# A change to a kernel

A Trainium2 kernel in raw Bass. Each change is traced through the code before it is run; then its result is given, and at the end why.

## The inputs

The reference program's inputs, by name, type and shape:

~~~text
x: float32 [16, 100, 256]
ctx_768: float32 [16, 361, 192]
mask_BxS2_bf1: bool [16, 361]
L0_attn_Wqkv: float32 [768, 256]
L0_attn_bqkv: float32 [768]
L0_attn_Wr: float32 [257, 16]
L0_attn_br: float32 [257]
L0_xattn_W_Q: float32 [256, 256]
L0_xattn_W_K: float32 [192, 256]
L0_xattn_W_V: float32 [192, 256]
L0_xattn_W_O: float32 [256, 256]
L0_xattn_ln_lat_g: float32 [256]
L0_xattn_ln_lat_b: float32 [256]
L0_xattn_ln_in_g: float32 [192]
L0_xattn_ln_in_b: float32 [192]
L0_ffn_U1: float32 [256, 64]
L0_ffn_V1: float32 [64, 1024]
L0_ffn_b1: float32 [1024]
L0_ffn_U2: float32 [1024, 64]
L0_ffn_V2: float32 [64, 256]
L0_ffn_b2: float32 [256]
L1_attn_qkv_w: float32 [768, 256]
L1_attn_qkv_b: float32 [768]
L1_attn_out_w: float32 [256, 256]
L1_attn_out_b: float32 [256]
L1_xattn_Wq: float32 [256, 256]
L1_xattn_Wk: float32 [192, 256]
L1_xattn_Wv: float32 [192, 256]
L1_xattn_Wo: float32 [256, 256]
L1_ffn_router_w: float32 [8, 256]
L1_ffn_router_b: float32 [8]
L1_ffn_w_up: float32 [8, 512, 256]
L1_ffn_w_down: float32 [8, 256, 512]
L1_ffn_shared_w_up: float32 [1, 512, 256]
L1_ffn_shared_w_down: float32 [1, 256, 512]
~~~

## The kernel

This version passes the check below. Parts that the changes do not touch are left out, as marked.

~~~python
from contextlib import ExitStack
import concourse.bass as bass
from concourse import mybir
from concourse.alu_op_type import AluOpType as ALU
ACT = mybir.ActivationFunctionType
AX = mybir.AxisListType.X
F32, BF16, U8 = mybir.dt.float32, mybir.dt.bfloat16, mybir.dt.uint8
F32R = mybir.dt.float32r
B, T, D = 16, 100, 256
S, DC = 361, 192
G = 4
GT = G * T
C = D // 128
CK = DC // 2
JT = [(0, 128), (128, 128), (256, S - 256)]
# ... lines 16 to 21 left out
HALO = 28
BIG = 3.3895313892515355e38
EPS = 1e-5
PIECES = [0, 0, 1, 0, 2, 1]
WPIECES = [0, 1, 0, 2, 0, 1]
NSTACK = 16 * len(PIECES)
WSLOTS = 3
LAG = 3
USES = {
    "pk0": dict(X0=1, S0=4, P1=3, X1=1, C1=1 + 9, X2=1, F2=1, X3=1, S3=4, P4=2, X4=1, C4=1 + 6, X5=1, M5=1),
    "pk1": dict(X0=1, S0=4, P1=4, X1=1, C1=1 + 12, X2=1, X3=1, S3=4, P4=3, X4=1, C4=1 + 9, X5=1, M5=E),
    "pa": dict(S0=7 + 32, C1=32, F2=4, S3=16, C4=64, M5=2 + 4),
    "pb": dict(S0=6 + 16, C1=24, F2=8, S3=16, C4=48, M5=NE * FC),
    "po": dict(S0=4, C1=4, F2=1, S3=4, C4=4),
    "ps": dict(S0=4, C1=12, S3=12, C4=12, M5=1),
    "pv": dict(S0=16, C1=8, S3=16, C4=16),
}
DEPTH = {"pa": 2, "pb": 2, "pk0": 1, "pk1": 1, "po": 1, "ps": 1}
def nth(ring, phase, i):
    before = 0
    for name, uses in USES[ring].items():
        if name == phase:
            assert i < uses, (ring, phase, i)
            return before + i + 1
        before += uses
    raise KeyError(phase)
S0_STEPS = {(h, s): [(n, 0)] for h in range(4) for s, n in enumerate(("content", "rows"))}
S0_STEPS[1, 1] += [("out", 0)]
S0_STEPS[3, 1] += [("norm", 0)]
S3_STEPS = {(h, 0): [("rows", 0)] for h in range(4)}
for h in range(1, 4):
    S3_STEPS[h, 0] += [("out", h - 1)]
S3_STEPS[2, 1] = [("q", 0)]
S3_STEPS[3, 1] = [("norm", 0)]
C1_STEPS = {
    (0, 0): [("turn", 0), ("head", 0)], (0, 1): [("keys", 0), ("head", 1), ("stats", 0)],
    (0, 2): [("keys", 1), ("head", 2), ("head", 3)], (0, 3): [("keysb", 0), ("cz", 0), ("values", 0)],
    (1, 0): [("head", 0), ("out", 0), ("head", 1)], (1, 1): [("head", 2), ("out", 1), ("head", 3)],
    (1, 2): [("out", 2), ("values", 1), ("q", 0)], (1, 3): [("values", 2), ("norm", 0)],
}
# ... lines 62 to 72 stand in the diff
C4_STEPS[3, 3] += [("norm", 0)]
S0_LAST = {(1, 1): [("turn", 0)], (2, 0): [("keys", 0)], (2, 1): [("keys", 1), ("values", 0)],
           (3, 0): [("values", 1)], (3, 1): [("values", 2), ("keysb", 0)]}
S3_LAST = {(0, 0): [("keys", 0)], (0, 1): [("keys", 1), ("split", 0)], (1, 0): [("split", 1), ("values", 0)],
           (1, 1): [("values", 1)], (2, 0): [("values", 2)]}
class Self:
    heads, scale, hgs, keys, tiles, lead = 16, 0.25, 4, T, [(0, T)], 2
    def __init__(self, phase, relative, steps, last, then):
        self.p, self.relative, self.steps, self.last, self.then = phase, relative, steps, last, then
class Cross:
    keys, tiles, relative, last = S, JT, False, {}
    def __init__(self, phase, pre, heads, scale, masked, lead, steps):
# ... lines 85 to 91 stand in the diff
    for name, i in L.steps.get((hg, slot), []):
        if name in ("turn", "keys", "split", "values", "keysb", "mask"):
            found += [(name, i, L, b + 1)] if b + 1 < G else []
        elif name in ("stats", "cz", "q"):
            found += [(name, i, L, b + 2)] if b + 2 < G else []
        elif name in ("out", "norm"):
            found += [(name, i, L, b - 1)] if b > 0 else []
        else:
            ahead = 3 if name == "content" else L.lead
            bb, hh = divmod(b * L.hgs + hg + ahead, L.hgs)
            if bb < G:
                found += [(name, 4 * hh + i if name == "head" else hh, L, bb)]
    if b == G - 1:
        found += [(name, i, L.then, 0) for name, i in L.last.get((hg, slot), [])]
    return found
def decoder(nc, a, out):
    with ExitStack() as ctx:
        def sb(name, shape, dt=F32):
            return ctx.enter_context(nc.sbuf_tensor(name, shape, dt))
        def sb_both(name, shape):
            with nc.sbuf_tensor(name, shape, F32) as plain:
                pass
            return plain, sb(name + "_r", shape, F32R)
        def sem(name):
            return ctx.enter_context(nc.semaphore(name))
        wqkv = {0: sb("wqkv0", [128, C, 3 * D]), 3: sb("wqkv3", [128, C, 3 * D])}
        bqk = {0: sb("bqk0", [128, 4]), 3: sb("bqk3", [128, 4])}
        bv = {0: sb("bv0", [T, D]), 3: sb("bv3", [T, D])}
        wq = {1: sb("wq1", [128, C, D]), 4: sb("wq4", [128, C, D])}
        wk = {1: sb("wk1", [CK, 2, D]), 4: sb("wk4", [CK, 2, D])}
        wv = {1: sb("wv1", [CK, 2, D]), 4: sb("wv4", [CK, 2, D])}
        wo = {1: sb("wo1", [128, C, D]), 3: sb("wo3", [128, C, D]), 4: sb("wo4", [128, C, D])}
        bo3 = sb("bo3", [T, D])
        lat_gb = sb("lat_gb", [128, 4])
        in_gb = sb("in_gb", [CK, 4])
        u1, v1 = sb("u1", [128, C, 128]), sb("v1", [128, FF])
        u2, v2 = sb("u2", [128, FF // 128, 128]), sb("v2", [128, D])
        b1c, one64 = sb("b1c", [128, FF // 128]), sb("one64", [128, 1])
        rw, rb = sb("rw", [128, C, E]), sb("rb", [T, E])
        rank8 = sb("rank8", [T, E])
# ... lines 132 to 160 left out
        bn6, bn6_cx = sb("bn6", [128, 4, 6]), sb("bn6_cx", [128, 3, 6])
        mv = sb("mv", [128, 4, 3, 2])
# ... lines 163 to 191 left out
        cx = region(42496, 128, [2, 3, DC], F32)
# ... lines 193 to 217 left out
        w_ffn, w_self3, w_cross4, w_router = sem("w_ffn"), sem("w_self3"), sem("w_cross4"), sem("w_router")
        made = sem("made")
        x_in, y_out = sem("x_in"), sem("y_out")
        group_sems = []
        def gsem(name):
            s = sem(name)
            group_sems.append(s)
            return s
        full = {r: gsem(f"{r}_full") for r in DEPTH}
        done = {r: gsem(f"{r}_done") for r in DEPTH}
        pv_done = gsem("pv_done")
        cx_in = [gsem("cx_in0"), gsem("cx_in1")]
        cT_in = [gsem("cT_in0"), gsem("cT_in1")]
        pieces_out, qstack_in = gsem("pieces_out"), gsem("qstack_in")
        half_in = [gsem(f"half_in{i}") for i in range(2 * WSLOTS)]
        down_used = gsem("down_used")
        half_hi, half_lo = gsem("half_hi"), gsem("half_lo")
        x_hi, x_lo = gsem("x_hi"), gsem("x_lo")
        hid_hi_made = gsem("hid_hi_made")
        hid_lo_made = gsem("hid_lo_made")
        pieces_made = gsem("pieces_made")
        q_high, q_mid = gsem("q_high"), gsem("q_mid")
        q_rest = gsem("q_rest")
        k0_made, k0_out, k0_in = gsem("k0_made"), gsem("k0_out"), gsem("k0_in")
        k_high, k_mid = gsem("k_high"), gsem("k_mid")
        k_split = gsem("k_split")
        k_out, k4_in = gsem("k_out"), [gsem("k4_in0"), gsem("k4_in1")]
        q4_in = [gsem("q4_in0"), gsem("q4_in1")]
        kTb_made = gsem("kTb_made")
        qbdb_made = gsem("qbdb_made")
        qbd_made = gsem("qbd_made")
        dshift_made = gsem("dshift_made")
        var_made = gsem("var_made")
        rstd_made = gsem("rstd_made")
        ln_done = gsem("ln_done")
        z_made = gsem("z_made")
        cz_made = gsem("cz_made")
        bias_made = gsem("bias_made")
        gated = gsem("gated")
        logit_made, exp_made = gsem("logit_made"), gsem("exp_made")
        comb_made = gsem("comb_made")
# ... lines 259 to 265 stand in the diff
        ASK = {k: i for i, k in enumerate(asked)}
        QBD = {"C1": 0, "S3": 4}
        QBDB = {"C1": 0, "S3": 8, "C4": 16}
        KTB = {"C1": 0, "S3": 4}
        def hg_of(L, b, hg):
            return {"S0": 0, "C1": 16, "S3": 24, "C4": 40}[L.p] + b * L.hgs + hg
        s0_fills = [("content", 0), ("content", 1), ("content", 2), ("rows", 0), ("rows", 1)]
        for u in range(4 * G):
            s0_fills += [("content", u + 3)] if u + 3 < 4 * G else []
            s0_fills += [("rows", u + 2)] if u + 2 < 4 * G else []
        def pa_content(b, hg):
            return nth("pa", "S0", 7 + s0_fills.index(("content", 4 * b + hg)))
        def pa_max(L, b, i):
            if L.p == "S0":
                return nth("pa", "S0", 7 + s0_fills.index(("rows", 4 * b + i)))
            return nth("pa", L.p, b * (4 if L.p == "S3" else L.heads) + i)
        def pb_exp(L, b, hg, jt):
            n = len(L.tiles)
            return nth("pb", L.p, (6 if L.p == "S0" else 0) + (b * L.hgs + hg) * n + jt)
        def q_fill(L, c):
            if isinstance(L, Self):
                return "pk0", nth("pk0", L.p, c)
            ring = ("pk0", "pk1")[c]
            return ring, nth(ring, L.p, 0)
        def half(k):
            return experts[:, k // 2 % WSLOTS, k % 2 * 1024:(k % 2 + 1) * 1024]
        def wait_half_used(engine, k):
            e = k // 2
            if k % 2:
                engine.wait_ge(down_used, e + 1)
            else:
                engine.wait_ge(full["pb"], nth("pb", "M5", e * FC + FC - 1))
        def half_parts(k):
            return wh_slots[k // 2 % WSLOTS][:, k % 2, :], experts_r[:, k // 2 % WSLOTS, k % 2 * 1024:(k % 2 + 1) * 1024]
        def kv_fill(L, b, ring, i):
            per = USES[ring][L.pre]
            if b == 0:
                return nth(ring, L.pre, i)
            return nth(ring, L.p, 1 + (b - 1) * per + i)
        with nc.Block() as block:
            @block.sync
# ... lines 307 to 317 left out
            def _(act):
# ... lines 319 to 334 left out
                act.dma_start(rowmask[:], a["mask"].rearrange("b s -> (b s)").partition_broadcast(T)).then_inc(w_cross4, 16)
# ... lines 336 to 372 left out
        with nc.Fori(0, B // G, 1) as g:
            with nc.Block() as block:
                @block.sync
                def _(sync):
# ... lines 377 to 389 left out
                    for b in range(G):
                        if b < 2:
                            sync.wait_ge(full["pa"], nth("pa", "S0", 6))
# ... lines 393 to 396 left out
                        sync.dma_start(cx[:, b % 2, 0:2, :], src[0:256, :].rearrange("(j p) d -> p j d", p=128)).then_inc(cx_in[b % 2], 16)
                        sync.dma_start(cx[0:S - 256, b % 2, 2, :], src[256:S, :]).then_inc(cx_in[b % 2], 16)
# ... lines 399 to 404 left out
                    for b in range(G):
# ... lines 406 to 410 left out
                        if b > 1:
                            sync.wait_ge(full["pb"], pb_exp(CROSS4, b - 2, 3, 2))
# ... lines 413 to 422 left out
                        if b < 2:
                            sync.wait_ge(full["pk1"], kv_fill(CROSS4, b, "pk1", 2))
                            load_cT(b + 2)
                    sync.wait_ge(full["pb"], pb_exp(CROSS4, G - 1, 3, 2))
# ... lines 427 to 431 left out
                    for b in range(G):
                        sync.wait_ge(ln_done, LN["M5"] + b + 1)
                        sync.dma_start(out[bass.ds(g * G + b, 1)].rearrange("a t d -> (a t) d"), x[:, b, :]).then_inc(y_out, 16)
                @block.tensor
                def _(pe):
# ... lines 437 to 466 left out
                    def positions():
                        pe.wait_ge(qstack_in, 16 * len(PIECES))
                        pe.wait_ge(pool_step, 1)
                        for k in range(13):
                            ring = "pa" if k % 2 == 0 else "pb"
                            n = nth(ring, "S0", k // 2)
# ... lines 473 to 478 left out
                    def turn(L, b):
                        s = b % 2
                        pe.wait_ge(cz_made, b + 1)
                        for c, ring in enumerate(("pk0", "pk1")):
                            n = kv_fill(L, b, ring, 0)
                            p = claim(ring, n)
                            for j, (j0, J) in enumerate(JT):
                                last = nc.tensor.transpose(p[0:CK, j0:j0 + J], cx[0:J, s, j, c * CK:(c + 1) * CK], ident[0:J, 0:J])
                            last.then_inc(full[ring], 1)
                    def wait_context(L, b):
                        if L is CROSS1:
# ... lines 490 to 494 left out
                    def keys(L, b, i):
                        wk_l = wk[1] if L is CROSS1 else wk[4]
                        if i == 0:
                            wait_context(L, b)
                        n = kv_fill(L, b, "pk0", (1 if L is CROSS1 else 0) + i)
# ... lines 500 to 503 left out
                    def values(L, b, i):
                        wv_l = wv[1] if L is CROSS1 else wv[4]
                        n = kv_fill(L, b, "pk1", (1 if L is CROSS1 else 0) + i)
                        p = claim("pk1", n)
                        j0, J = JT[i]
                        for k in range(2):
                            last = mm(p[0:J, 0:D], cT[:, b % 2, k, j0:j0 + J], wv_l[:, k, :], start=(k == 0), stop=(k == 1))
# ... lines 511 to 537 left out
                    def head(L, b, h):
                        if L is CROSS4:
# ... lines 540 to 545 left out
                    def exp_scores(L, b, hg, j):
# ... lines 547 to 549 left out
                        j0, J = L.tiles[j]
                        p = claim("pb", pb_exp(L, b, hg, j))[0:J, 0:4 * T]
                        if L.relative:
                            mm(p, ident[0:T, 0:T], s0[:, s, 4 * hg:4 * hg + 4, :].rearrange("p h t -> p (h t)"), start=True, stop=False)
                        elif L is CROSS4:
# ... lines 555 to 560 left out
                            mm(p, negones[:, 0:J], dshift[:, d % 4, :], start=True, stop=True)
                            for u in range(4):
                                h = 4 * hg + u
                                last = mm(p[:, u * T:(u + 1) * T], k4stack[0:NSTACK, s, h, j0:j0 + J], q4stack[0:NSTACK, h, b * T:(b + 1) * T],
# ... lines 565 to 567 left out
                        else:
                            chunk = 4 * hg // (L.heads // C)
                            k = kT[:, chunk, b * T:(b + 1) * T] if isinstance(L, Self) else kxT[:, s, chunk, j0:j0 + J]
# ... lines 571 to 575 left out
                        mm(p, negones[:, 0:J], dshift[:, d % 4, :], start=False, stop=True).then_inc(full["pb"], 1)
                    def times_v(L, b, hg):
# ... lines 578 to 588 left out
                        for j, (j0, J) in enumerate(L.tiles):
                            pe.wait_ge(done["pb"], pb_exp(L, b, hg, j))
                            for u in range(4):
# ... lines 592 to 594 left out
                                else:
                                    v = vx[0:J, b % 2, j, 32 * h:32 * h + 32]
                                last = mm(p[32 * u:32 * u + 32, hg * T:(hg + 1) * T], v, pT[0:J, slot, j, u * T:(u + 1) * T],
                                          start=(j == 0), stop=(j == last_tile), skip_group_check=True)
                        if L is CROSS1:
                            for j, (j0, J) in enumerate(L.tiles):
                                for u in range(4):
                                    last = mm(p[32 * u:32 * u + 32, (2 + hg) * T:(3 + hg) * T], ones32[0:J, :], pT[0:J, slot, j, u * T:(u + 1) * T],
                                              start=(j == 0), stop=(j == last_tile), skip_group_check=True)
                        last.then_inc(pv_done, 1)
                    def epilogue(L, li, b, part):
# ... lines 606 to 613 left out
                        elif L.relative:
                            return
                        elif part == 1:
# ... lines 617 to 627 left out
                    def steps_beside(L, li, b, hg, slot):
                        for name, i, M, bb in beside(L, b, hg, slot):
                            if name == "turn":
                                turn(M, bb)
                            elif name == "keys":
                                keys(M, bb, i)
                            elif name == "values":
                                values(M, bb, i)
                            elif name == "content":
                                content(bb, i)
                            elif name == "rows":
                                rows(M, bb, i)
                            elif name == "head":
                                head(M, bb, i)
                            elif name == "out":
                                epilogue(M, li, bb, i)
                    def attention(L, li):
# ... lines 645 to 654 left out
                        for u in range(G * L.hgs):
                            b, hg = divmod(u, L.hgs)
# ... lines 657 to 659 left out
                            if u > 0:
                                times_v(L, (u - 1) // L.hgs, (u - 1) % L.hgs)
                            steps_beside(L, li, b, hg, len(L.tiles))
                        times_v(L, G - 1, L.hgs - 1)
# ... lines 664 to 672 left out
                    self_project(0, SELF0)
                    positions()
                    pe.wait_ge(w_cross1, 96)
                    attention(SELF0, 0)
                    transpose_x("X1", z, z_made, [b + 1 for b in range(G)])
# ... lines 678 to 682 left out
                    transpose_x("X2", x, ln_done, [LN["C1"] + b + 1 for b in range(G)])
# ... lines 684 to 704 left out
                    transpose_x("X3", x, ln_done, [LN["F2"] + b + 1 for b in range(G)])
# ... lines 706 to 708 left out
                    transpose_x("X4", x, ln_done, [LN["S3"] + b + 1 for b in range(G)])
                    wait_xT("X4")
                    for i in range(C):
                        project_T(*q_fill(CROSS4, i), wq[4], 128 * i)
                    attention(CROSS4, 4)
                    pe.wait_ge(w_router, 48)
                    transpose_x("X5", x, ln_done, [LN["C4"] + b + 1 for b in range(G)])
# ... lines 716 to 773 left out
                def _(act):
# ... lines 775 to 779 left out
                    def project_q(L):
                        for c in range(C):
                            ring, n = q_fill(L, c)
                            act.wait_ge(full[ring], n)
                            if L is CROSS4:
                                fn(pieces[:, 0, c, :], bank(ring, n)[:, 0:GT], ACT.Copy).then_inc(q_high, 1)
                            fn(qT[:, c, :], bank(ring, n)[:, 0:GT], ACT.Copy).then_inc(done[ring], 1)
                        if L is CROSS4:
# ... lines 788 to 795 left out
                    def steps_beside(L, b, hg, slot):
                        for name, i, M, bb in beside(L, b, hg, slot):
# ... lines 798 to 801 left out
                            elif name == "keys" and M is CROSS4:
# ... lines 803 to 807 left out
                            elif name == "split":
                                act.wait_ge(done["pk0"], kv_fill(M, bb, "pk0", i))
                                fn(k_low[:, 0, i, :], k_rest[:, i, :], ACT.Copy).then_inc(k_mid, 1)
                            elif name == "keys":
                                n = kv_fill(M, bb, "pk0", (1 if M is CROSS1 else 0) + i)
                                act.wait_ge(full["pk0"], n)
                                fn(kxT[:, bb % 2, i, :], bank("pk0", n)[:, 0:S], ACT.Copy).then_inc(done["pk0"], 1)
                    def attention(L):
                        for u in range(G * L.hgs):
                            b, hg = divmod(u, L.hgs)
# ... lines 818 to 820 left out
                            for j, (j0, J) in enumerate(L.tiles):
                                n = pb_exp(L, b, hg, j)
                                act.wait_ge(full["pb"], n)
                                src, dst = bank("pb", n)[0:J, 0:4 * T], pT[0:J, d % 3, j, :]
                                scale = 1.0 if L.relative else L.scale
                                if L is CROSS4:
                                    if hg == 0 and j == 0:
                                        act.wait_ge(bias_made, 3 * b + 3)
                                    fn(dst, src, ACT.Exp, bias=colbias[0:J, b % 2, j:j + 1], scale=scale).then_inc(done["pb"], 1)
# ... lines 830 to 836 left out
                    def heads_out(L, b):
                        act.wait_ge(pv_done, hg_of(L, b, L.hgs - 1) + 1)
# ... lines 839 to 846 left out
                    self_project(0, SELF0)
                    for k in range(1, 13, 2):
                        n = nth("pb", "S0", k // 2)
# ... lines 850 to 852 left out
                    attention(SELF0)
# ... lines 854 to 874 left out
                    project_q(CROSS4)
                    attention(CROSS4)
# ... lines 877 to 906 left out
                def _(pool):
                    steps = [0]
                    def block_diagonal(L, b):
                        per = L.heads // C
                        m = mask16 if per == 8 else mask32
                        for c in range(C):
                            dst = qbd[:, b % 2, c * per * T:(c + 1) * per * T].rearrange("p (h t) -> p h t", h=per)
                            q = qT[:, c, b * T:(b + 1) * T].unsqueeze(1).broadcast_to([128, per, T])
                            ins = nc.gpsimd.tensor_tensor(dst, q, m[:].unsqueeze(2).broadcast_to([128, per, T]), ALU.mult)
                        ins.then_inc(qbd_made, 1)
                    def diagonal_shifts(L, b, hg):
                        d = hg_of(L, b, hg)
                        if d >= 4:
                            for_L, bb, hh = owner(d - 4)
                            pool.wait_ge(full["pb"], pb_exp(for_L, bb, hh, len(for_L.tiles) - 1))
                        pool.wait_ge(done["pa"], pa_max(L, b, 4 * hg + 3 if isinstance(L, Cross) else hg))
                        dst = dshift[:, d % 4, :].rearrange("p (h t) -> p h t", h=4)
                        i3 = ident[0:T, 0:T].unsqueeze(1).broadcast_to([T, 4, T])
                        m = shift[:, b % 2, 4 * hg:4 * hg + 4].unsqueeze(2).broadcast_to([T, 4, T])
                        nc.gpsimd.tensor_tensor(dst, i3, m, ALU.mult).then_inc(dshift_made, 1)
                    def owner(d):
                        for L in (SELF0, CROSS1, SELF3, CROSS4):
                            d0 = hg_of(L, 0, 0)
                            if d0 <= d < d0 + G * L.hgs:
                                return L, (d - d0) // L.hgs, (d - d0) % L.hgs
                    def inverse_std(what, b):
                        r = ASK[(what, b)]
                        P, n = (128, 3) if what == "cx" else (T, 1)
                        pool.wait_ge(var_made, r + 1)
                        nc.gpsimd.tensor_scalar(vare[0:P, r % 4, 0:n], mv[0:P, r % 4, 0:n, 1], EPS, None, ALU.add).then_inc(pool_step, 1)
                        steps[0] += 1
                        pool.wait_ge(pool_step, steps[0])
                        nc.gpsimd.tensor_tensor(rstd[0:P, r % 4, 0:n], vare[0:P, r % 4, 0:n], neghalf[0:P, 0:n], ALU.pow).then_inc(rstd_made, 1)
                    def attention(L):
                        ph = L.p
                        for c in range(C):
                            ring, n = q_fill(L, c)
                            pool.wait_ge(done[ring], n)
                        if L in (CROSS1, SELF3):
                            block_diagonal(L, 0)
                        for hg in range(L.lead):
# ... lines 948 to 958 stand in the diff
                            if L is CROSS1 and hg == 0 and b + 2 < G:
                                inverse_std("cx", b + 2)
                            if L is CROSS1 and b > 0 and hg == L.hgs - 1:
                                inverse_std(ph, b - 1)
                            if L in (CROSS1, SELF3) and hg == 0 and b + 1 < G:
                                if b > 0:
                                    pool.wait_ge(full["pb"], pb_exp(L, b - 1, L.hgs - 1, len(L.tiles) - 1))
                                block_diagonal(L, b + 1)
                        if L is not SELF0:
                            inverse_std(ph, G - 1)
                    pool.memset(qstack[NSTACK:NSTACK + 3], 1.0).then_inc(pool_step, 1)
                    steps[0] += 1
                    pool.wait_ge(pool_step, 1)
                    pool.wait_ge(w_const, 128)
                    attention(SELF0)
                    for what, b in (("z", 2), ("S0", 3), ("z", 3)):
                        inverse_std(what, b)
                    attention(CROSS1)
                    pool.wait_ge(pv_done, hg_of(CROSS1, G - 1, 1) + 1)
                    pool.memset(vx[:], 1.0).then_inc(vx_ones, 1)
                    for b in range(G):
                        inverse_std("F2", b)
                    attention(SELF3)
                    attention(CROSS4)
                    for k in range(2 * NE):
                        pool.wait_ge(half_hi, k + 1)
                        nc.gpsimd.tensor_tensor(half_parts(k)[1], half(k), half_parts(k)[0].bitcast(F32), ALU.subtract).then_inc(half_lo, 1)
                    for b in range(G):
                        inverse_std("M5", b)
                @block.vector
                def _(dve):
                    v = nc.vector
                    steps = [0]
                    def then(ins):
                        ins.then_inc(dve_step, 1)
                        steps[0] += 1
                        dve.wait_ge(dve_step, steps[0])
                    def copy_xT(ph):
                        n = nth("pk1", ph, 0)
                        dve.wait_ge(full["pk1"], n)
                        v.tensor_copy(xT[:, 1, :], bank("pk1", n)[:, 0:GT]).then_inc(done["pk1"], 1)
                    def moments(src, what, b):
                        r = ASK[(what, b)]
                        then(v.bn_stats(bn6[0:T, r % 4, :], src))
                        v.bn_aggr(mv[0:T, r % 4, 0, :], bn6[0:T, r % 4, :]).then_inc(var_made, 1)
                    def normalised(dst, src, what, b, signal):
                        r = ASK[(what, b)]
                        dve.wait_ge(rstd_made, r + 1)
                        v.tensor_scalar(dst, src, mv[0:T, r % 4, 0, 0:1], rstd[0:T, r % 4, 0:1], ALU.subtract, ALU.mult).then_inc(signal, 1)
                    def split(src, last_copy, dst, made):
                        dve.wait_ge(done["pk0"], last_copy)
                        then(v.tensor_copy(dst[:, 0], src[:]))
                        then(v.tensor_tensor(rest[:], src[:], dst[:, 0], ALU.subtract))
                        then(v.tensor_copy(dst[:, 1], rest[:]))
                        v.tensor_tensor(dst[:, 2], rest[:], dst[:, 1], ALU.subtract).then_inc(made, 1)
                        dve.wait_ge(made, 1)
                    def add_x(src, b, ring_n=None, ring="ps", residual=None):
                        ins = v.tensor_tensor(y[:, b % 2, :], src, (x if residual is None else residual)[:, b, :], ALU.add)
                        if ring_n is None:
                            then(ins)
                        else:
                            ins.then_inc(done[ring], 1)
                            dve.wait_ge(done[ring], ring_n)
                    def sums_and_norms(ph, first):
                        for b in range(G + 1):
                            if b < G:
                                n = nth("pa", ph, first + b)
                                if b > 1:
                                    dve.wait_ge(ln_done, LN[ph] + b - 1)
                                dve.wait_ge(full["pa"], n)
                                add_x(bank("pa", n)[0:T, 0:D], b, n, "pa")
                                moments(y[:, b % 2, :], ph, b)
                            if b > 0:
                                normalised(x[:, b - 1, :], y[:, (b - 1) % 2, :], ph, b - 1, ln_done)
                    def self_values(li, L):
                        for b in range(G):
                            n = nth("pk1", L.p, b)
                            dve.wait_ge(full["pk1"], n)
                            v.tensor_tensor(v16[:, b, :, 0:16], bank("pk1", n)[0:T, 0:D].rearrange("p (h d) -> p h d", h=16),
                                            bv[li][:].rearrange("p (h d) -> p h d", h=16), ALU.add).then_inc(done["pk1"], 1)
                    def context_stats(b):
# ... lines 1040 to 1058 stand in the diff
                        dve.wait_ge(full["pk1"], n)
                        v.tensor_scalar(cT[:, b % 2, 1, :], bank("pk1", n)[0:CK, 0:S], in_gb[:, 1:2], in_gb[:, 3:4], ALU.mult, ALU.add).then_inc(done["pk1"], 1)
                    def values(L, b, i):
                        s, (j0, J) = b % 2, JT[i]
                        n = kv_fill(L, b, "pk1", (1 if L is CROSS1 else 0) + i)
                        dve.wait_ge(full["pk1"], n)
                        src = bank("pk1", n)[0:J, 0:D]
                        if L is CROSS1:
                            ins = v.tensor_copy(vx[0:J, s, i, 0:D], src)
                        else:
                            dve.wait_ge(vx_ones, 1)
                            ins = v.tensor_copy(vx[0:J, s, i, :].rearrange("p (h d) -> p h d", h=16)[:, :, 0:16], src.rearrange("p (h d) -> p h d", h=16))
                        ins.then_inc(done["pk1"], 1)
                    def keys_bf16(L, b):
                        dve.wait_ge(done["pk0"], kv_fill(L, b, "pk0", USES["pk0"][L.pre] - 1))
                        v.tensor_copy(kxTb[:, b % 2, :, 0:S], kxT[:, b % 2, :, :]).then_inc(kTb_made, 1)
                    def mask_bias(b, batch):
                        row = rowmask[:, bass.ds(batch * S, S)]
                        v.tensor_scalar(rowbias[:, b % 2, :], row, 1.0, BIG, ALU.subtract, ALU.mult).then_inc(bias_made, 1)
                        for P, j0, j1 in ((128, 0, 2), (S - 256, 2, 3)):
                            col = colmask[0:P, j0:j1, bass.ds(batch, 1)].rearrange("p j a -> p (j a)")
                            v.tensor_scalar(colbias[0:P, b % 2, j0:j1], col, 1.0, BIG * CROSS4.scale, ALU.subtract, ALU.mult).then_inc(bias_made, 1)
                    def q_bf16(L, b, chunks=range(C)):
                        per = L.heads // C
                        m = mask16 if per == 8 else mask32
                        for c in chunks:
                            if b == 0:
                                ring, n = q_fill(L, c)
                                dve.wait_ge(done[ring], n)
                            dst = qbdb[:, b % 2, c * per * T:(c + 1) * per * T].rearrange("p (h t) -> p h t", h=per)
                            q = qT[:, c, b * T:(b + 1) * T].unsqueeze(1).broadcast_to([128, per, T])
                            v.tensor_tensor(dst, q, m[:].unsqueeze(2).broadcast_to([128, per, T]), ALU.mult).then_inc(qbdb_made, 1)
                    def content(b, hg):
                        n = pa_content(b, hg)
                        dve.wait_ge(full["pa"], n)
                        v.scalar_tensor_tensor(
                            out=s0[:, b % 2, 4 * hg:4 * hg + 4, :], in0=bank("pa", n)[0:T, 0:4 * T].rearrange("p (h t) -> p h t", h=4), scalar=SELF0.scale,
                            in1=pos.rearrange("p (h b) t -> p h b t", b=G)[:, 4 * hg:4 * hg + 4, b, :],
                            op0=ALU.mult, op1=ALU.add).then_inc(done["pa"], 1)
                    def wait_shift(L, b):
                        if b > 1:
                            dve.wait_ge(dshift_made, hg_of(L, b - 2, L.hgs - 1) + 1)
# ... lines 1101 to 1118 left out
                    def epilogue(L, b, part):
                        per = 1 if L.relative else 3
                        if part == 0:
# ... lines 1122 to 1125 left out
                            if L is CROSS1:
# ... lines 1127 to 1131 left out
                            then(v.reciprocal(rec[:, 0:H], sums))
                            v.tensor_tensor(o[:].rearrange("p (h d) -> p h d", h=H), heads, rec[:, 0:H].unsqueeze(2).broadcast_to([T, H, D // H]), ALU.mult).then_inc(done["ps"], 1)
                            if L.relative:
                                dve.wait_ge(done["ps"], n)
                                add_x(o[:], b, residual=z)
                                moments(y[:, b % 2, :], L.p, b)
                        elif L.relative:
                            return
                        elif part == 1:
# ... lines 1141 to 1143 left out
                        else:
# ... lines 1145 to 1147 left out
                            if L is SELF3:
                                then(v.tensor_tensor(y[:, b % 2, :], y[:, b % 2, :], bo3[:], ALU.add))
                            moments(y[:, b % 2, :], L.p, b)
                    def steps_beside(L, b, hg, slot):
                        for name, i, M, bb in beside(L, b, hg, slot):
                            if name == "turn":
                                turned(M, bb)
                            elif name == "keys" and M is CROSS4:
# ... lines 1156 to 1158 left out
                            elif name == "split":
                                dve.wait_ge(k_mid, 2 * bb + i + 1)
                                v.tensor_tensor(k_low[:, 1, i, :], k_rest[:, i, :], k_low[:, 0, i, :], ALU.subtract).then_inc(k_split, 1)
                            elif name == "values":
                                values(M, bb, i)
                            elif name == "keysb":
                                keys_bf16(M, bb)
                            elif name == "content":
                                content(bb, i)
                            elif name == "rows":
                                row_maxima(M, bb, i)
                            elif name == "head":
                                head_maxima(M, bb, i)
                            elif name == "stats":
                                context_stats(bb)
                            elif name == "cz":
                                context_normalised(bb)
                            elif name == "q":
                                dve.wait_ge(full["pa"], pa_max(M, bb - 2, (4 if isinstance(M, Self) else M.heads) - 1))
                                q_bf16(M, bb)
                            elif name == "mask":
                                if bb > 1:
                                    dve.wait_ge(done["pb"], pb_exp(M, bb - 2, M.hgs - 1, 2))
                                mask_bias(bb, g * G + bb)
                            elif name == "out":
                                epilogue(M, bb, i)
                            elif name == "norm":
                                normalised(x[:, bb, :], y[:, bb % 2, :], M.p, bb, ln_done)
                    def attention(L):
                        if L is CROSS4:
                            q_bf16(L, 0, [0])
                            dve.wait_ge(q_high, C)
                            for c in range(C):
                                ring, n = q_fill(L, c)
                                dve.wait_ge(done[ring], n)
                            v.tensor_tensor(rest[:], qT[:], pieces[:, 0], ALU.subtract).then_inc(q_rest, 1)
                            q_bf16(L, 0, [1])
                            dve.wait_ge(q_mid, 1)
                            v.tensor_tensor(pieces[:, 2], rest[:], pieces[:, 1], ALU.subtract).then_inc(pieces_made, 1)
                        elif not L.relative:
                            q_bf16(L, 0)
                        else:
                            for hg in range(3):
                                content(0, hg)
                        for hg in range(L.lead):
                            if isinstance(L, Self):
                                row_maxima(L, 0, hg)
                            else:
                                for h in range(4 * hg, 4 * hg + 4):
                                    head_maxima(L, 0, h)
                        if not L.relative:
# ... lines 1210 to 1227 stand in the diff
                            moments(x[:, 3, :], "z", 3)
                            normalised(z[:, 3, :], x[:, 3, :], "z", 3, z_made)
                            return
                        for part in range(3):
                            epilogue(L, G - 1, part)
                        normalised(x[:, G - 1, :], y[:, (G - 1) % 2, :], L.p, G - 1, ln_done)
                    dve.wait_ge(x_in, (g + 1) * 16)
                    dve.wait_ge(y_out, g * (16 * G) + 1)
                    copy_xT("X0")
                    dve.wait_ge(w_self0, 48)
                    for b in range(G):
                        n = nth("pk1", "S0", b)
                        dve.wait_ge(full["pk1"], n)
                        v.tensor_tensor(v16[:, b, :, 0:16], bank("pk1", n)[0:T, 0:D].rearrange("p (h d) -> p h d", h=16),
                                        bv[0][:].rearrange("p (h d) -> p h d", h=16), ALU.add).then_inc(done["pk1"], 1)
                        if b == 1:
                            split(qT, nth("pk0", "S0", C - 1), pieces, pieces_made)
                    split(kT, nth("pk0", "S0", 3), k0_pieces, k0_made)
                    for k in range(0, 13, 2):
                        n = nth("pa", "S0", k // 2)
                        w = min(8, T - 8 * k)
                        dve.wait_ge(full["pa"], n)
                        v.tensor_copy(pos[:, :, 8 * k:8 * k + w], bank("pa", n)[0:T, 0:64 * w].rearrange("p (i m) -> p m i", i=w)).then_inc(done["pa"], 1)
                    dve.wait_ge(done["pa"], nth("pa", "S0", 6))
                    dve.wait_ge(done["pb"], nth("pb", "S0", 5))
                    dve.wait_ge(w_cross1, 96)
                    attention(SELF0)
                    n = nth("pk1", "X1", 0)
                    dve.wait_ge(full["pk1"], n)
                    v.tensor_scalar(xT[:, 1, :], bank("pk1", n)[:, 0:GT], lat_gb[:, 1:2], lat_gb[:, 3:4], ALU.mult, ALU.add).then_inc(done["pk1"], 1)
                    attention(CROSS1)
                    copy_xT("X2")
                    sums_and_norms("F2", 0)
                    copy_xT("X3")
                    dve.wait_ge(w_self3, 96)
                    self_values(3, SELF3)
                    dve.wait_ge(done["pk0"], nth("pk0", "S3", 3))
                    v.tensor_copy(kTb[:], kT[:]).then_inc(kTb_made, 1)
                    attention(SELF3)
                    dve.wait_ge(w_cross4, 112)
                    mask_bias(0, g * G)
                    copy_xT("X4")
                    attention(CROSS4)
# ... lines 1271 to 1273 left out
                    dve.wait_ge(pv_done, hg_of(CROSS4, G - 1, 3) + 1)
# ... lines 1275 to 1286 left out
                    then(v.tensor_reduce(top[:, 0:4], c[0], AX, ALU.max))
# ... lines 1288 to 1290 left out
                    def pick_first(src, dst, t):
                        then(v.tensor_reduce(top[:, t:t + 4], src, AX, ALU.max))
                        then(v.tensor_tensor(c[8], src, over_e(top[:, t:t + 4]), ALU.is_equal))
                        then(v.tensor_tensor(c[9], c[8], ranks, ALU.mult))
                        then(v.tensor_reduce(top[:, t + 4:t + 8], c[9], AX, ALU.max))
                        then(v.tensor_tensor(dst, c[9], over_e(top[:, t + 4:t + 8]), ALU.is_equal))
                    pick_first(c[2], c[3], 4)
                    then(v.scalar_tensor_tensor(out=c[4], in0=c[3], scalar=-2.0, in1=c[2], op0=ALU.mult, op1=ALU.add))
                    pick_first(c[4], c[5], 12)
                    then(v.tensor_tensor(c[6], c[3], c[5], ALU.add))
                    then(v.tensor_tensor(c[7], c[6], c[2], ALU.mult))
                    then(v.tensor_reduce(top[:, 20:24], c[7], AX, ALU.add))
                    then(v.reciprocal(top[:, 24:28], top[:, 20:24]))
                    then(v.memset(ctop[:, :], 0.0))
# ... lines 1305 to 1327 left out
def kernel(**inputs):
# ... lines 1329 to 1367 left out
    a["mask"] = i["mask_BxS2_bf1"].view(np.uint8)
    a["maskT"] = a["mask"].T
# ... lines 1370 to 1397 left out
~~~

## The check

Each version is built for the chip and then run in the instruction-level simulator with its race detector on. The run must end, and the outputs must be finite and agree with the reference within bounds. A version can fail by a data race, a semaphore race, a deadlock, NaN or inf, wrong values, a read of memory that it has not written, or a refusal by the build. The simulator fills memory that was never written with NaN and refuses most reads of bytes that still belong to an earlier tile.

## Change 1, to the kernel above

~~~diff
--- before.py
+++ after.py
@@ -62,11 +62,11 @@
 C4_STEPS = {(h, s): [("head", s)] for h in range(4) for s in range(4)}
 C4_STEPS[0, 0] += [("keys", 0)]
 C4_STEPS[0, 1] += [("keys", 1), ("split", 0)]
-C4_STEPS[0, 2] += [("split", 1)]
+C4_STEPS[0, 2] += [("split", 1), ("mask", 0)]
 C4_STEPS[0, 3] += [("values", 0)]
 C4_STEPS[1, 0] += [("out", 0)]
 C4_STEPS[1, 1] += [("values", 1)]
-C4_STEPS[1, 2] += [("values", 2), ("mask", 0)]
+C4_STEPS[1, 2] += [("values", 2)]
 C4_STEPS[1, 3] += [("q", 0)]
 C4_STEPS[2, 1] += [("out", 1)]
 C4_STEPS[3, 0] += [("out", 2)]
@@ -85,7 +85,7 @@
         self.p, self.pre, self.heads, self.scale, self.masked = phase, pre, heads, scale, masked
         self.hgs, self.lead, self.steps = heads // 4, lead, steps
 CROSS1 = Cross("C1", "P1", 8, float(32 ** -0.5), False, 1, C1_STEPS)
-CROSS4 = Cross("C4", "P4", 16, 0.25, True, 2, C4_STEPS)
+CROSS4 = Cross("C4", "P4", 16, 0.25, True, 3, C4_STEPS)
 SELF0, SELF3 = Self("S0", True, S0_STEPS, S0_LAST, CROSS1), Self("S3", False, S3_STEPS, S3_LAST, CROSS4)
 def beside(L, b, hg, slot):
     found = []
@@ -259,7 +259,7 @@
         vx_ones = gsem("vx_ones")
         dve_step, pool_step = gsem("dve_step"), gsem("pool_step")
         LN = {"S0": 0, "C1": 4, "F2": 8, "S3": 12, "C4": 16, "M5": 20}
-        asked = [("S0", 0), ("z", 0), ("cx", 0), ("S0", 1), ("z", 1), ("cx", 1), ("S0", 2), ("z", 2), ("S0", 3), ("z", 3)]
+        asked = [("S0", 0), ("z", 0), ("S0", 1), ("cx", 0), ("z", 1), ("S0", 2), ("cx", 1), ("z", 2), ("S0", 3), ("z", 3)]
         asked += [("cx", 2), ("cx", 3)] + [("C1", b) for b in range(G)]
         for ph in ("F2", "S3", "C4", "M5"):
             asked += [(ph, b) for b in range(G)]
@@ -948,11 +948,13 @@
                             diagonal_shifts(L, 0, hg)
                         for u in range(G * L.hgs):
                             b, hg = divmod(u, L.hgs)
-                            if L is SELF0 and hg == 0 and b >= 2:
+                            if L is SELF0 and hg == 1 and b >= 2:
                                 inverse_std("z", b - 2)
-                            if L is SELF0 and hg == 1 and b >= 2:
+                            if L is SELF0 and hg == 2 and b > 0:
+                                inverse_std("S0", b - 1)
+                            if L is SELF0 and hg == 2 and b >= 2:
                                 inverse_std("cx", b - 2)
-                            if L.hgs == 4 and b > 0 and hg == L.hgs - 1:
+                            if L is not SELF0 and L.hgs == 4 and b > 0 and hg == L.hgs - 1:
                                 inverse_std(ph, b - 1)
                             if u + L.lead < G * L.hgs:
                                 diagonal_shifts(L, (u + L.lead) // L.hgs, (u + L.lead) % L.hgs)
@@ -1040,19 +1042,16 @@
                         s, r = b % 2, ASK[("cx", b)]
                         dve.wait_ge(cx_in[s], 32 * (b // 2 + 1))
                         for j, (j0, J) in enumerate(JT):
-                            then(v.bn_stats(bn6_cx[0:J, j, :], cx[0:J, s, j, :]))
+                            ins = v.bn_stats(bn6_cx[0:J, j, :], cx[0:J, s, j, :])
+                        then(ins)
                         for j, (j0, J) in enumerate(JT):
                             ins = v.bn_aggr(mv[0:J, r % 4, j, :], bn6_cx[0:J, j, :])
-                            if j < 2:
-                                then(ins)
                         ins.then_inc(var_made, 1)
                     def context_normalised(b):
                         s, r = b % 2, ASK[("cx", b)]
                         dve.wait_ge(rstd_made, r + 1)
                         for j, (j0, J) in enumerate(JT):
                             ins = v.tensor_scalar(cx[0:J, s, j, :], cx[0:J, s, j, :], mv[0:J, r % 4, j, 0:1], rstd[0:J, r % 4, j:j + 1], ALU.subtract, ALU.mult)
-                            if j < 2:
-                                then(ins)
                         ins.then_inc(cz_made, 1)
                     def turned(L, b):
                         n = kv_fill(L, b, "pk1", 0)
@@ -1210,18 +1209,23 @@
                             q_bf16(L, 1)
                         for u in range(G * L.hgs):
                             b, hg = divmod(u, L.hgs)
-                            if L is SELF0 and b >= 2 and hg == 0:
-                                context_stats(b - 2)
                             for slot in range(len(L.tiles) + 1):
                                 steps_beside(L, b, hg, slot)
-                            if L is SELF0 and b >= 2 and hg == 1:
-                                normalised(z[:, b - 2, :], x[:, b - 2, :], "z", b - 2, z_made)
-                                context_normalised(b - 2)
-                            if L is SELF0 and b >= 1 and hg == 3:
-                                dve.wait_ge(ln_done, b)
-                                moments(x[:, b - 1, :], "z", b - 1)
+                            if L is SELF0 and b >= 2:
+                                if hg == 0:
+                                    dve.wait_ge(ln_done, b - 1)
+                                    moments(x[:, b - 2, :], "z", b - 2)
+                                elif hg == 1:
+                                    context_stats(b - 2)
+                                elif hg == 2:
+                                    normalised(z[:, b - 2, :], x[:, b - 2, :], "z", b - 2, z_made)
+                                elif b == 2:
+                                    context_normalised(0)
                         if L is SELF0:
+                            dve.wait_ge(ln_done, 3)
+                            moments(x[:, 2, :], "z", 2)
                             epilogue(L, G - 1, 0)
+                            context_normalised(1)
                             normalised(z[:, 2, :], x[:, 2, :], "z", 2, z_made)
                             normalised(x[:, 3, :], y[:, 1, :], "S0", 3, ln_done)
                             dve.wait_ge(ln_done, LN["C1"])
~~~

### Trace

1. The hunks.
- `C4_STEPS`: `("mask", 0)` moves from (1,2) to (0,2). It touches `rowbias`, `colbias`, `bias_made`.
- `CROSS4.lead` goes from 2 to 3. It touches ring "pa", `shift`, `dshift`, `qbdb`, the key loads.
- `asked` is reordered: `var_made`, `rstd_made`, slots `r % 4` of `bn6`, `mv`, `vare`, `rstd`.
- Pool `attention`: the SELF0 `inverse_std` calls move.
- `context_stats` and `context_normalised` lose inner `then` waits: `bn6_cx`, `mv`, `cx`, `dve_step`.
- DVE `attention`: the "z" and "cx" work of SELF0 moves, with new `ln_done` waits and a new tail.

2. Does the order of `var_made` increments match `asked`? "out" at (hg 1, slot 1) gives S0 b-1. DVE issues S0 0 at (b1,hg1), z0 at (2,0), S0 1 then cx0 at (2,1), z1 at (3,0), S0 2 then cx1 at (3,1), and in the tail z2, S0 3, z3. That is r = 0..9 as the new list has them.
Pool issues S0 0 at (1,2), z0 at (2,1), S0 1 and cx0 at (2,2), z1 at (3,1), S0 2 and cx1 at (3,2), then `("z", 2), ("S0", 3), ("z", 3)`. The `L is not SELF0` guard prevents a second S0 call. Both counters therefore reach r+1 exactly for item r.

3. Can SELF0 wait in a cycle?
- Pool at (b,1) waits for z b-2, made at the end of DVE's (b,0). PE's (b,0) needs `dshift` (b,0), which pool made at (b-1,2).
- Pool at (b,2) waits for the end of DVE's (b,1). PE's (b,1) needs `dshift` from pool's (b-1,3).
- DVE at (2,2) waits for `rstd_made` 2, from pool's (2,1). At (2,3) "norm" waits for 3 and `context_normalised(0)` for 4, both from pool's (2,2).
- `turn` of context 0 at (3,1) has `pe.wait_ge(cz_made, b + 1)`, met at the end of DVE's (2,3). `turn` 1 at C1 (0,0) waits for 2, given in the tail, where r=6 needs `rstd_made` 7 from pool's (3,2).
- `ln_done` 1 at (2,0), 2 at (3,0) and 3 in the tail come from DVE's own norms at (1,3), (2,3), (3,3). They also order each read of `x[:, b-2]` after its write.
Every wait points to an earlier step.

4. Is a slot `r % 4` overwritten before its reader is done?
- r4 (slot 0, at (3,0)): r0 was read at (1,3), covered by `ln_done` 2.
- r5 (slot 1, at (3,1)): r1 was read at (2,2). Later DVE completions were waited for, among them `ln_done` 2.
- r6 (slot 2): r2 was read at (2,3), the very instruction that gives `ln_done` 2.
- r7 (slot 3): r3 was read at (2,3). r8 (slot 0): r4 was read at (3,2). r9 (slot 1): r5 was read at (3,3). All lie before `dve.wait_ge(ln_done, 3)`.
- r10 (slot 2) and r11 (slot 3) are written in C1, after the tail read r6 and r7 and waited on `ln_done, LN["C1"]` = 4.
Pool writes `vare` and `rstd` for r only after `var_made` r+1, and DVE had by then waited on `rstd_made` r-3. `z[:, b-2]` is overwritten at (b,2), after its residual read at (b-1,1). The ring of four holds.

5. Do the "cx" items read unwritten bytes? Pool reads `mv[0:128, r % 4, 0:3, 1]`, while tile j=2 writes 105 partitions only. Any filling of partitions 105..127 is left out. Old cx slots were 2, 1, 2, 3 (r = 2, 5, 10, 11); the new ones are 3, 2, 2, 3 (r = 3, 6, 10, 11). No slot joins the set, and the consumers read `0:J` only.

6. The removed `then` waits. The three `bn_stats` write disjoint `bn6_cx[0:J, j, :]`, the three `bn_aggr` disjoint `mv[.., j, :]`, the three `tensor_scalar` disjoint `cx[.., j, :]`. The one read-after-write, stats to aggregate, keeps `then(ins)` on the third. Does it cover j = 0, 1? The Trainium skill, "VectorE: DVE Perf Modes", warns that a same-engine read-after-write is stale without a semaphore, and states that a semaphore or one intervening DVE op removes this; here j = 0, 1 have both. It also states that an op waits for the pipe to empty unless it pairs in the quadrant case, and all operands here start at partition 0. `steps[0]` counts only calls of `then`, so `dve_step` stays consistent. `bn6_cx` is rewritten for cx1 after the wait on `rstd_made` 4, which follows `var_made` 4.

7. Lead 3, counts. The opening loops cover heads 0..11 of b=0. Step u adds group u+3 while `bb < G`: u=0 gives (0,3), u=1 gives (1,0), u=12 gives (3,3). That makes 12 + 13·4 = 64 fills, equal to `C4=64`, in the order of `pa_max`.
`dshift`: d = 40, 41, 42, 43 wait on SELF3 groups 36..39. At u=1, d=44 takes slot 0 and waits for `full["pb"]` of d=40's last tile. In general d-4 = step u-1, which needs nothing from pool's step u. At u=12, d=55 waits on 51. `wait_shift` for b=2 asks for `dshift_made` 44 at step (1,1), long given.
Pool's `inverse_std("C4", b-1)` at hg 3 waits for "out" 2 at DVE's (b,3,0); `dshift` for that step came three trips before.

8. Lead 3, inputs of the earlier heads. Head 0 of b+1 now runs at (b,1,0).
- `qbdb`: batches 0 and 1 are made in the opening, both chunks of batch 0 before the first `head_maxima`. Batch b+2 is made at (b,1,3) after `full["pa"]` of head 15 of b, now filled at (b,0,3).
- Keys: "keys" and "split" for b+1 end at (b,0,2). On sync, lines 413 to 422 come after `pb_exp(CROSS4, b - 2, 3, 2)` and before the wait on values 2. For sync's b=1 that wait ends at PE's (0,1,2), ahead of the need for batch 3 at (2,0,0).
- The waits inside PE's `head` and its opening (540 to 545, 645 to 654) are left out.
Nothing printed lets a head run before its operands or block on a later step.

9. The mask move. `mask_bias(bb)` at (b,0,2) precedes head 0 of bb at (b,1,0); at the old (1,2) it would have followed it. For bb=2, `dve.wait_ge(done["pb"], pb_exp(M, 0, 3, 2))` frees `colbias` slot 0. That exp also follows the `head_maxima` of batch 0 through `done["pa"]` and `dshift_made`, which frees `rowbias` slot 0. For bb=1 slot 1 was last used in the previous group. `bias_made` still rises by 3 per batch in order, so ACT's `3 * b + 3` is met earlier. `head_maxima` itself is left out.

10. Weighing. The counters agree on all engines, no cycle appeared, and the slot rings hold. The riskiest printed access is `bn_aggr` reading `bn6_cx` for j = 0, 1, closed by `then(ins)` after the third `bn_stats`. Next is `dshift` slot d % 4 under lead 3, closed by `pool.wait_ge(full["pb"], pb_exp(for_L, bb, hh, ...))`. A residual possibility is a data race in the omitted waits of `head`. The version is expected to pass.

Verdict before the run: it passes the check (chance of passing: 82 in 100).

### Result

The version passed the check.

## Why change 1 passed

A near version failed with a data race:

~~~text
RaceCondition: Single-core race (core 0)
WRITE(mv) without proper synchronization with prior op READ(mv) which is Pool instruction #23, but this WRITE is only synchronized with Pool instructions through #18.
Prior Instruction I-4189 :  PL TensorScalarPtr wait:S[var_made]>=3 out=[dt.float32@vare_set+6:[[12, 128], [1, 3]]] in=[dt.float32@mv_set+13:[[24, 128], [2, 3]], 0.00001] op0=AluOpType.add reverse0=False op1=AluOpType.bypass reverse1=False apply_transpose=False is_tensor_scalar_addr=False is_scalar_tensor_tensor=False is_tensor_tensor_scan=False negate_second_output=False  update:S[pool_step]++1
[cut]
~~~

From that version to this one:

~~~diff
--- before.py
+++ after.py
@@ -260,5 +260,5 @@
         dve_step, pool_step = gsem("dve_step"), gsem("pool_step")
         LN = {"S0": 0, "C1": 4, "F2": 8, "S3": 12, "C4": 16, "M5": 20}
-        asked = [("S0", 0), ("z", 0), ("cx", 0), ("S0", 1), ("z", 1), ("cx", 1), ("S0", 2), ("z", 2), ("S0", 3), ("z", 3)]
+        asked = [("S0", 0), ("z", 0), ("S0", 1), ("cx", 0), ("z", 1), ("S0", 2), ("cx", 1), ("z", 2), ("S0", 3), ("z", 3)]
         asked += [("cx", 2), ("cx", 3)] + [("C1", b) for b in range(G)]
         for ph in ("F2", "S3", "C4", "M5"):
@@ -951,7 +951,9 @@
                             if L is SELF0 and hg == 1 and b >= 2:
                                 inverse_std("z", b - 2)
+                            if L is SELF0 and hg == 2 and b > 0:
+                                inverse_std("S0", b - 1)
                             if L is SELF0 and hg == 2 and b >= 2:
                                 inverse_std("cx", b - 2)
-                            if L.hgs == 4 and b > 0 and hg == L.hgs - 1:
+                            if L is not SELF0 and L.hgs == 4 and b > 0 and hg == L.hgs - 1:
                                 inverse_std(ph, b - 1)
                             if u + L.lead < G * L.hgs:
~~~

The weakest place is the pair of counters `var_made` and `rstd_made`. The rule comes from the code: `pool.wait_ge(var_made, r + 1)` means "item r is written" only if VectorE increments in the order of `asked`. After the change VectorE issues S0 0, z 0, S0 1, cx 0, z 1, S0 2, cx 1, z 2, S0 3, z 3, and the new `asked` lists exactly that (hunk 1).

The near version kept the old list, where `("cx", 0)` has r = 2. I-4189 is that item: `var_made>=3`, `mv_set+13` is slot 2 (2·6 + 1), three columns. The third increment there came from S0 1, so Pool could read slot 2 before `context_stats(0)` filled it. The write is cut from the message; of the printed writes only that function's `bn_aggr` fits, since the next write to slot 2 (S0 2, r = 6 in the old list) follows VectorE's wait for `rstd_made` 4, which covers this read. The same lines stand in the passing version, where cx 0 has r = 3 and the wait for 4 is met by that `bn_aggr` loop itself.

Hunk 2 puts `inverse_std("S0", b - 1)` before `inverse_std("cx", b - 2)`, so `rstd_made` counts in the same order; hunk 1 alone would leave Pool issuing r = 3 before r = 2 (not run).

On a chip. No chip run of this version is shown, and a pass in the simulator leaves that open.

The trace in hindsight. The forecast was right. Step 2 decided it by matching both engines' order to `asked`; step 10 ranked `bn6_cx` and `dshift` as riskiest, while the near version broke on that order. Step 6 misstates the Trainium skill, "VectorE: DVE Perf Modes": "an op waits for the pipe to empty unless it pairs in the quadrant case". The page says an op that is not held starts earlier, and that the drain is no visibility fence; `then(ins)` carries that step. The counts of steps 2 to 5 and 7 to 9 recount correctly. Steps 5, 8 and 9 rested on left-out lines (the filling of `mv`, PE's `head`, `head_maxima`); the pass settles them for the simulator only.

To carry over. When a change moves the calls that increment a shared counting semaphore, list each engine's increments in issue order and compare them item by item with the table that turns an item into a wait value (here `asked`), for both the forward and the return counter.
